# A change to a kernel

A Trainium2 kernel in raw Bass. Each change is traced through the code before it is run; then its result is given, and at the end why.

## The inputs

From the reference program:

~~~python
kernel_name = 'mk_lm_tower_d1_tok_ids512_r4_d8a1a0'
~~~

The reference program's inputs, by name, type and shape:

~~~text
x: int32 [2, 1024]
L0_tok_emb_table: float32 [50257, 128]
L0_tok_gate_table: float32 [50257, 1]
L0_tok_expert_w: float32 [5, 128, 128]
L0_tok_expert_b: float32 [5, 128]
L0_attn_A_log: float32 [2, 128, 16]
L0_attn_W_B: float32 [2, 128, 16]
L0_attn_b_B: float32 [2, 16]
L0_attn_W_C: float32 [2, 128, 16]
L0_attn_b_C: float32 [2, 16]
L0_attn_W_dt: float32 [2, 128, 128]
L0_attn_b_dt: float32 [2, 128]
L0_attn_D_skip: float32 [2, 128]
L0_attn_W_mix: float32 [2, 128, 128]
L0_attn_b_mix: float32 [2, 128]
L0_attn_ln_g: float32 [2, 128]
L0_attn_ln_b: float32 [2, 128]
L0_attn_W_dec: float32 [128, 128]
L0_attn_b_dec: float32 [128]
L0_ffn_Wr: float32 [128, 8]
L0_ffn_br: float32 [8]
L0_ffn_W1: float32 [8, 128, 512]
L0_ffn_b1: float32 [8, 512]
L0_ffn_W2: float32 [8, 512, 128]
L0_ffn_b2: float32 [8, 128]
~~~

## The kernel

This version passes the check below. Parts that the changes do not touch are left out, as marked.

~~~python
import concourse.bass as bass
from concourse import mybir
from contextlib import ExitStack
F32, BF16 = mybir.dt.float32, mybir.dt.bfloat16
I32, U32 = mybir.dt.int32, mybir.dt.uint32
ALU = mybir.AluOpType
ACT = mybir.ActivationFunctionType
AX = mybir.AxisListType
class Chain:
    def __init__(self, engine, semaphore):
        self.engine, self.semaphore, self.count = engine, semaphore, 0
    def mark(self, instruction):
        instruction.then_inc(self.semaphore, 1)
        self.count += 1
        return self.count
    def need(self, count):
        self.engine.wait_ge(self.semaphore, count)
    def link(self, instruction):
        self.need(self.mark(instruction))
def tower_kernel(nc, ids, emb_gate, tok_w, tok_b, A_log, W_B, b_B, W_C, b_C, W_dt, b_dt,
                 D_skip, W_mix, b_mix, ln_g, ln_b, W_dec, b_dec, Wr, br, W1, b1, W2, b2, out):
    P = 128
    VOCAB, D = emb_gate.shape[0], emb_gate.shape[1] - 1
    NT = ids.shape[1]
    T = NT * P
    NSEQ, L = 2, T // 2
    NL = A_log.shape[1]
    NS = A_log.shape[2]
    ET = tok_w.shape[1]
    NE = Wr.shape[1]
    FF = W1.shape[2]
    FC = FF // P
    TOPK = 2
    CAP = -(-5 * T * TOPK // (4 * NE))
    ROWS = NE * CAP
    ST = CAP // P
    HALF = 512
    TPG = HALF // D
    NG = NT // TPG
    NPH = NL * NSEQ
    GU = 4
    NQ = NS // GU
# ... lines 43 to 52 stand in the diff
        def sb(name, shape, dt=F32):
            return ctx.enter_context(nc.sbuf_tensor(name, shape, dt))
        def sem(name):
            return ctx.enter_context(nc.semaphore(name))
        ident = sb("ident", [P, P])
        iota_d = sb("iota_d", [P, P])
        sel = sb("sel", [P, NS, P], BF16)
        tri = sb("tri", [P, P], BF16)
        ones_bf = sb("ones_bf", [P, P], BF16)
        mean_w = sb("mean_w", [P, P])
        iota_e = sb("iota_e", [P, NE])
        iota_cap = sb("iota_cap", [P, NE])
        not_first = sb("not_first", [P, NE, NT])
# ... lines 66 to 75 left out
        wdec = sb("wdec", [P, D])
        bdec_bc = sb("bdec_bc", [P, D])
        wr = sb("wr", [P, NE])
        br_bc = sb("br_bc", [P, NE])
# ... lines 80 to 82 left out
        idf = sb("idf", [P, 2, NT])
# ... lines 84 to 88 left out
        tok = sb("tok", [P, NT, D])
        stats = sb("stats", [P, NT, 6])
        mv = sb("mv", [P, NT, 2])
        rstd = sb("rstd", [P, 3, NT])
        hT = [sb(f"hT{i}", [P, T]) for i in range(2)]
# ... lines 94 to 102 left out
        work = sb("work", [P, 2, L])
        big = sb("big", [P, NS, L])
        z = h_ring[:, 2:4, :].rearrange("p a b -> p (a b)").rearrange("p (j d) -> p j d", d=D)
        out_sb = h_ring[:, 0:2, :].rearrange("p a b -> p (a b)").rearrange("p (j d) -> p j d", d=D)
        ps = ctx.enter_context(nc.psum_tensor("ps", [P, 8 * HALF], F32))
        def bank(i, n=1):
            return ps[:, i * HALF:(i + n) * HALF]
        emb = big[:, 0:3, :].rearrange("p a b -> p (a b)")[:, 0:NT * (D + 1)].rearrange("p (j d) -> p j d", d=D + 1)
# ... lines 111 to 126 stand in the diff
        pr = sb("pr", [P, NT, NE])
        rmax = sb("rmax", [P, 4, NT])
        m8 = sb("m8", [P, NT, 8])
        i8 = sb("i8", [P, NT, 8], U32)
        i8f = sb("i8f", [P, NT, TOPK])
        ohk = [sb(f"ohk{k}", [P, NT, NE]) for k in range(TOPK)]
        routed = sb("routed", [P, NT, NE], BF16)
        cnt = sb("cnt", [P, NE, NT])
# ... lines 135 to 156 stand in the diff
            mean_ready bmix_mean folded masked xT_ready xT_copied biases_in biases_ready
# ... lines 158 to 166 stand in the diff
        w_in = [sem(f"w_in{i}") for i in range(2)]
        rows_in = [sem(f"rows_in{i}") for i in range(2)]
        rows_out = [sem(f"rows_out{i}") for i in range(2)]
        got = [sem(f"got{g}") for g in range(NG)]
        block = ctx.enter_context(nc.Block())
        def halves(ap):
            return [ap[:, h * HALF:(h + 1) * HALF] for h in range(2)]
        def tokens(p):
            return slice((p % NSEQ) * L, (p % NSEQ + 1) * L)
        def h_in(p):
            return hT[p // NSEQ % 2][:, tokens(p)]
        def h_out(p):
# ... lines 179 to 184 stand in the diff
                    piece()
            for q in range(NQ):
                n0 = GU * q
                if any(n in pieces for n in range(n0, n0 + GU - 1)):
# ... lines 189 to 195 left out
        H_RING, A_RING, G_RING = GU, GU, GU
        HID_RING, OUT_RING = 2, 1
        Y_LAG = 2
        PE_POST = (2, 4)
        PE_PREP = (9, 11)
        ACT_POST = (3, 5, 8, 10)
# ... lines 202 to 207 stand in the diff
        @block.sync
        def _(sp):
            sp.dma_start(ids_sb[:, :], ids).then_inc(ids_in, 16)
            sp.dma_start(tokw[:, :, :], tok_w).then_inc(tok_in, 16)
            sp.wait_ge(biases_zero, 1)
            for i in range(3):
                sp.dma_start(bc[32 * i:32 * i + 1, 0:ET * D], tok_b).then_inc(biases_in, 16)
# ... lines 215 to 220 left out
            for dst, src in loads:
                sp.dma_start(dst, src).then_inc(weights_in, 16)
            sp.wait_ge(wbc_zero, 2)
            for i, (w, b) in enumerate(((W_B, b_B), (W_B, b_B), (W_B, b_B), (W_C, b_C))):
                sp.dma_start(wbc[:, :, 32 * i:32 * i + NS], w).then_inc(wbc_in, 16)
                sp.dma_start(bbc[32 * i:32 * i + NS, :], b).then_inc(wbc_in, 16)
# ... lines 227 to 259 stand in the diff
                load_rows(i, i)
            with sp.Fori(0, NE // 2 - 1) as k:
                for i in range(2):
# ... lines 263 to 272 stand in the diff
                sp.dma_start(out[:, js, :], out_sb[:, js, :]).then_inc(out_stored, 16)
            sp.wait_ge(out_stored, 16 * NSEQ)
        @block.gpsimd
        def _(pool):
# ... lines 277 to 280 left out
            v.affine_select(ident[:, :], ident[:, :], [[-1, P]], ALU.not_equal, 1.0, 0, 1).then_inc(ident_ready, 1)
# ... lines 282 to 302 left out
            for p in range(NPH):
                def pair(n, q, i, behind):
                    pool.wait_ge(c_in[q], 16 * (p + 1))
                    for r in range(2):
                        u = NS * p + n + r
                        pool.wait_ge(scanned, A_RING + u + 1)
                        pool.wait_ge(y_added, u + 1)
                        v.tensor_tensor(g_ring[:, i + r, :], h_ring[:, i + r, :], big[:, n + r, :], ALU.mult)\
                            .then_inc(g_ready, 1)
# ... lines 312 to 331 stand in the diff
            own = Chain(act, chain_act)
            v.preload_act_table_set("natural_log_exp_and_others")
            act.wait_ge(weights_in, 16 * N_LOADS)
            own.link(v.activation(negA[:, :, :], negA[:, :, :], ACT.Exp))
            v.activation(negA[:, :, :], negA[:, :, :], ACT.Copy, scale=-1.0).then_inc(negA_ready, 1)
            def reciprocal_root(dst, var, tmp):
                own.link(v.activation(tmp, var, ACT.Ln, bias=eps_col[:, :]))
                return v.activation(dst, tmp, ACT.Exp, scale=-0.5)
# ... lines 340 to 344 left out
            def normalise(g):
                js = slice(TPG * g, TPG * (g + 1))
                act.wait_ge(var_ready, g + 1)
                reciprocal_root(rstd[:, 0, js], mv[:, js, 1], rstd[:, 1, js]).then_inc(rstd_ready, 1)
                act.wait_ge(shift_ready, g + 1)
                for j in range(TPG * g, TPG * (g + 1)):
                    last = v.activation(z[:, j, :], tok[:, j, :], ACT.Identity, bias=rstd[:, 2, j:j + 1],
                                        scale=rstd[:, 0, j:j + 1])
                last.then_inc(z_ready, 1)
# ... lines 354 to 390 left out
            def centre(p):
                l = p // NSEQ
                act.wait_ge(mixed, p + 1)
                v.activation(work[:, 0, :], two_banks(p), ACT.Square, bias=cols[:, 2, l:l + 1]).then_inc(squared, 1)
                v.activation(work[:, 1, :], two_banks(p), ACT.Identity, bias=cols[:, 2, l:l + 1]).then_inc(centred, 1)
            def root(p):
                act.wait_ge(var_psum, p + 1)
                reciprocal_root(two_banks(p), two_banks(p), two_banks(p)).then_inc(rstd_psum, 1)
            def scale_norm(p):
                l = p // NSEQ
# ... lines 401 to 406 stand in the diff
            for p in range(NPH):
                def pair(n, q, i, behind):
                    for r in range(2):
                        u = NS * p + n + r
                        act.wait_ge(scanned, u + 1)
                        nn = n + r
                        v.activation(a_ring[:, i + r, :], dt[:, p % 2, :], ACT.Exp,
                                     scale=negA[:, p // NSEQ, bass.ds(nn, 1)]).then_inc(a_ready, 1)
                        if r == 0:
                            behind(n)
                act.wait_ge(dt_ready, p + 1)
                pieces = {}
# ... lines 419 to 441 stand in the diff
                for f in range(FC):
                    act.wait_ge(hid_psum, FC * e + f + 1)
                    v.activation(hid[:, f, :].rearrange("p (a b) -> p a b", a=2),
                                 bank(2 * (f % 2), 2).rearrange("p (a b) -> p a b", a=2)[:, :, 0:CAP // 2],
                                 ACT.Gelu, bias=b1_sb[:, e, f:f + 1]).then_inc(hid_ready, 1)
        @block.vector
        def _(dve):
# ... lines 449 to 454 left out
            own.link(v.tensor_scalar(idf[:, 1, :], idf[:, 0, :], 0.0, float(VOCAB), ALU.is_lt, ALU.mult))
            own.link(v.tensor_tensor(idf[:, 0, :], idf[:, 0, :], idf[:, 1, :], ALU.add))
            own.link(v.tensor_scalar(idf[:, 0, :], idf[:, 0, :], 0.0, float(VOCAB - 1), ALU.max, ALU.min))
            v.tensor_copy(idx[:, :], idf[:, 0, :]).then_inc(idx_ready, 1)
            v.memset(bc[0:96, 0:ET * D], 0.0).then_inc(biases_zero, 1)
            v.memset(wbc[:, :, :], 0.0).then_inc(wbc_zero, 1)
# ... lines 461 to 466 stand in the diff
            v.memset(zero, 0.0).then_inc(zero_ready, 1)
            bias, first, left, second = bc[0:96, 0:ET * D], split[1][:, 0:ET * D], rest[:, 0:ET * D], part[:, 0:ET * D]
            dve.wait_ge(biases_in, 16 * 3)
            own.link(v.tensor_copy(first, bias))
            own.link(v.tensor_tensor(left, bias, first, ALU.subtract))
# ... lines 472 to 484 left out
            def gates(h):
                js = slice(h * NT // NSEQ, (h + 1) * NT // NSEQ)
# ... lines 487 to 518 left out
            def normalise(g, ready):
                dve.wait_ge(ready, g + 1)
                for j in range(TPG * g, TPG * (g + 1)):
                    last = v.tensor_scalar(z[:, j, :], tok[:, j, :], mv[:, j, 0:1], rstd[:, 0, j:j + 1],
                                           ALU.subtract, ALU.mult)
                return last
            def moments(g):
                for j in range(TPG * g, TPG * (g + 1)):
                    n = own.mark(v.bn_stats(stats[:, j, :], tok[:, j, :]))
                own.need(n)
                for j in range(TPG * g, TPG * (g + 1)):
                    last = v.bn_aggr(mv[:, j, :], stats[:, j, :])
                return last
# ... lines 532 to 552 left out
            def shift(g):
                dve.wait_ge(rstd_ready, g + 1)
                js = slice(TPG * g, TPG * (g + 1))
# ... lines 556 to 560 left out
            for g in range(NG):
# ... lines 562 to 565 left out
                moments(g).then_inc(var_ready, 1)
                if g == 0:
                    gates(1)
                    shift(0)
                if g + 2 < NG:
                    mask(g + 2)
# ... lines 572 to 577 stand in the diff
            def second_rest(p):
                dve.wait_ge(split_second, p + 1)
                v.tensor_copy(split[p % 2][32:64, :], part[32:64, :])
                own.link(v.tensor_tensor(rest[:, :], rest[:, :], part[:, :], ALU.subtract))
                v.tensor_copy(split[p % 2][64:96, :], rest[64:96, :]).then_inc(split_ready, 1)
            def normed(p):
                dve.wait_ge(rstd_psum, p + 1)
                v.tensor_tensor(two_banks(p), work[:, 1, :], two_banks(p), ALU.mult).then_inc(z_psum, 1)
# ... lines 586 to 591 stand in the diff
            dve.wait_ge(dt_parts, 1)
            own.link(v.tensor_tensor(dt[:, 0, :], work[:, 0, :], work[:, 1, :], ALU.add))
            v.tensor_tensor(du[:, 0, :], dt[:, 0, :], h_in(0), ALU.mult).then_inc(dt_ready, 1)
            for p in range(NPH):
                def pair(n, q, i, behind):
                    for r in range(2):
                        u = NS * p + n + r
                        dve.wait_ge(b_ready, u + 1)
                        v.tensor_tensor(bank(2 * r, 2), du[:, p % 2, :], bank(2 * r, 2), ALU.mult).then_inc(u_done, 1)
                    for r in range(2):
# ... lines 602 to 604 left out
                        dve.wait_ge(g_ready, u + 1)
                        v.tensor_tensor_scan(h_ring[:, i + r, :], a_ring[:, i + r, :], bank(2 * r, 2), 0.0,
                                             ALU.mult, ALU.add).then_inc(scanned, 1)
                        if r == 0:
                            behind(n)
                dve.wait_ge(dt_ready, p + 1)
                pieces = {}
# ... lines 612 to 696 stand in the diff
                for i in range(2):
                    e = 2 * k
                    rows_next(e + i + 1, 1 - i)
                    output(e + i, i)
            rows_next(NE - 1, 1)
# ... lines 702 to 708 stand in the diff
                                                     (tok if k == 0 else out_sb)[:, j, :], ALU.mult, ALU.add)
                        if k == 0:
                            n = own.mark(ins)
                        else:
                            ins.then_inc(out_ready, 1)
                    own.need(n)
        @block.tensor
        def _(pe):
            v = nc.tensor
            def mm(out_ap, lhsT, rhs, start=True, stop=True):
                return v.matmul(out_ap, lhsT, rhs, start=start, stop=stop)
            def wide(out_ap, lhsT, rhs, start=True, stop=True):
                for o, r in zip(halves(out_ap), halves(rhs)):
                    last = mm(o, lhsT, r, start, stop)
# ... lines 723 to 726 left out
            def transpose_x(g):
# ... lines 728 to 730 left out
                for q in range(TPG):
                    last = v.transpose(bank(0)[:, q * P:(q + 1) * P], xm[g % 2][:, q, :], ident[:, :])
# ... lines 733 to 773 left out
            def spread_b(p, n, r):
                pe.wait_ge(scanned, NS * p + n + 3)
                for h in range(2):
                    last = mm(bank(2 * r + h), sel[0:96, n, :], split[p % 2][:, h * HALF:(h + 1) * HALF])
                last.then_inc(b_ready, 1)
            def add_y(p, n):
# ... lines 780 to 782 left out
                pe.wait_ge(g_ready, H_RING + NS * p + n + 1)
                wide(two_banks(p), ident[:, :], g_ring[:, n % GU, :], False, n == NS - 1).then_inc(y_added, 1)
                if n == NS - 1:
                    pe.wait_ge(y_added, G_RING + NS * (p + 1))
                    pe.sem_inc(y_ready, 1)
            def mix(p):
                pe.wait_ge(gelu_done, p + 1)
                wide(two_banks(p), wmix[:, p // NSEQ, :], work[:, 0, :]).then_inc(mixed, 1)
            def variance(p):
# ... lines 792 to 797 stand in the diff
            pe.wait_ge(consts_ready, 1)
            project_bc(0)
# ... lines 800 to 803 left out
            for p in range(NPH):
                pieces = {}
# ... lines 806 to 811 stand in the diff
                for n in range(NS):
                    ahead, behind = NS * p + n + 2, NS * p + n - Y_LAG
                    if ahead < NS * NPH:
                        if ahead % NS == 0:
                            pe.wait_ge(split_ready, ahead // NS + 1)
                        spread_b(ahead // NS, ahead % NS, n % 2)
                    if behind >= 0:
                        add_y(behind // NS, behind % NS)
                    for piece in pieces.get(n, []):
# ... lines 821 to 856 stand in the diff
                pe.wait_ge(w_in[i], 16 * (e - i) + 32)
                for f in range(FC):
                    pe.wait_ge(hid_ready, FC * e + f + 1)
                    for h in range(2):
                        last = mm(bank(2 * (f % 2) + h)[:, 0:CAP // 2], w1b[i][:, f * P:(f + 1) * P],
                                  xeT[i][:, h * CAP // 2:(h + 1) * CAP // 2])
                    last.then_inc(hid_psum, 1)
            def outputs(e, i):
                pe.wait_ge(hid_ready, FC * e + FC + HID_RING)
                pe.wait_ge(out_copied, e + 1)
                for t in range(ST):
                    for f in range(FC):
                        last = mm(bank(6, 2)[:, t * D:(t + 1) * D], hid[:, f, t * P:(t + 1) * P], w2b[i][:, f, :],
# ... lines 870 to 883 left out
def kernel(x, L0_tok_emb_table, L0_tok_gate_table, L0_tok_expert_w, L0_tok_expert_b, L0_attn_A_log, L0_attn_W_B,
# ... lines 885 to 892 left out
    B, S = n(x).shape
    E, D, F = n(L0_ffn_W1).shape
# ... lines 895 to 916 left out
    got = r.results[0]["out"]
    return got.transpose(1, 0, 2).reshape(B, S, D)
~~~

## The check

Each version is built for the chip and then run in the instruction-level simulator with its race detector on. The run must end, and the outputs must be finite and agree with the reference within bounds. A version can fail by a data race, a semaphore race, a deadlock, NaN or inf, wrong values, a read of memory that it has not written, or a refusal by the build. The simulator fills memory that was never written with NaN and refuses most reads of bytes that still belong to an earlier tile.

## Change 1, to the kernel above

~~~diff
--- before.py
+++ after.py
@@ -43,10 +43,12 @@
     EPS = 1e-5
     STEP = D // ET
     EXACT = float(2 ** 23)
+    FAR = 4 * T
+    TPS = NT // NSEQ
     N_LOADS = 14
     assert ROWS % P == 0 and CAP % P == 0 and NS == 16
-    x_rows = nc.dram_tensor("x_rows", [ROWS, D], F32, kind="Internal").ap()
-    y_rows = nc.dram_tensor("y_rows", [ROWS, D], F32, kind="Internal").ap()
+    x_rows = nc.dram_tensor("x_rows", [ROWS, D + 2], F32, kind="Internal").ap()
+    y_tok = nc.dram_tensor("y_tok", [TOPK * T, D], F32, kind="Internal").ap()
     c_dram = nc.dram_tensor("c_dram", [NPH, NS, L], F32, kind="Internal").ap()
     ctx = ExitStack()
     with ctx:
@@ -111,16 +113,19 @@
         mk = big[:, 14, 0:HALF].rearrange("p (q d) -> p q d", d=D)
         xm = [big[:, 3, i * HALF:(i + 1) * HALF].rearrange("p (q d) -> p q d", d=D) for i in range(2)]
         xT = [big[:, 15, i * HALF:(i + 1) * HALF] for i in range(2)]
-        zero = big[:, 4:14, :].rearrange("p a b -> p (a b)")[:, 0:ROWS * D // P]
+        zero = big[:, 4:14, :].rearrange("p a b -> p (a b)")[:, 0:ROWS * (D + 2) // P]
         flat = big[:, :, :].rearrange("p a b -> p (a b)")
-        w1b = [flat[:, i * FF:(i + 1) * FF] for i in range(2)]
-        w2b = [flat[:, (2 + i) * FF:(3 + i) * FF].rearrange("p (c d) -> p c d", d=D) for i in range(2)]
-        o0 = 4 * FF
-        xb = [flat[:, o0 + i * CAP:o0 + (i + 1) * CAP].rearrange("p (t d) -> p t d", d=D) for i in range(2)]
-        xeT = [flat[:, o0 + (2 + i) * CAP:o0 + (3 + i) * CAP] for i in range(2)]
-        ob = [flat[:, o0 + (4 + i) * CAP:o0 + (5 + i) * CAP].rearrange("p (t d) -> p t d", d=D) for i in range(2)]
-        o1 = o0 + 6 * CAP
-        hid = flat[:, o1:o1 + FC * CAP].rearrange("p (f c) -> p f c", f=FC)
+        z2 = flat[:, 0:NT * (D + 2)].rearrange("p (j c) -> p j c", c=D + 2)
+        o0 = 3 * L
+        w1b = [flat[:, o0 + i * FF:o0 + (i + 1) * FF] for i in range(2)]
+        w2b = [flat[:, o0 + (2 + i) * FF:o0 + (3 + i) * FF].rearrange("p (c d) -> p c d", d=D) for i in range(2)]
+        o1, XW = o0 + 4 * FF, ST * (D + 2)
+        xb = [flat[:, o1 + i * XW:o1 + (i + 1) * XW].rearrange("p (t c) -> p t c", c=D + 2) for i in range(2)]
+        o2 = o1 + 2 * XW
+        xeT = [flat[:, o2 + i * CAP:o2 + (i + 1) * CAP] for i in range(2)]
+        ob = [flat[:, o2 + (2 + i) * CAP:o2 + (3 + i) * CAP].rearrange("p (t d) -> p t d", d=D) for i in range(2)]
+        o3 = o2 + 4 * CAP
+        hid = flat[:, o3:o3 + FC * CAP].rearrange("p (f c) -> p f c", f=FC)
         picked = [a_ring[:, 2 * k:2 * k + 2, :].rearrange("p a b -> p (a b)").rearrange("p (j d) -> p j d", d=D)
                   for k in range(TOPK)]
         lg = sb("lg", [P, NT, NE])
@@ -135,22 +140,24 @@
         cum = sb("cum", [P, NE, NT])
         pos = sb("pos", [P, NT, NE])
         slot = sb("slot", [P, NT, NE])
-        tmp = sb("tmp", [P, NT, NE])
+        tmp4 = [sb(f"tmp{i}", [P, NT // 2, NE]) for i in range(4)]
         wk = sb("wk", [P, TOPK, NT])
         posk = sb("posk", [P, TOPK, NT])
         keep = sb("keep", [P, TOPK, NT])
         slotk = sb("slotk", [P, TOPK, NT])
         into = sb("into", [P, TOPK, NT], U32)
-        outof = sb("outof", [P, TOPK, NT], U32)
+        is_second = sb("is_second", [P, ST])
+        dest = sb("dest", [P, ST])
+        dest_i = [sb(f"dest_i{i}", [P, ST], U32) for i in range(2)]
         (ids_in, tok_in, weights_in, wbc_in, wbc_zero, idx_ready, consts_ready, zero_ready, zeroed, negA_ready,
          filled, ident_ready, sel_ready, biases_zero, shift_ready,
          mean_ready, bmix_mean, folded, masked, xT_ready, xT_copied, biases_in, biases_ready,
          y_tok_ready, combined, var_ready, rstd_ready, z_ready, zT_ready, hT_ready,
          dt_psum, dt_parts, dt_ready, bc_psum, bc_ready, c_stored, split_first, split_second, split_ready,
          b_ready, a_ready, u_done, scanned, g_ready, y_added, y_ready, gelu_done, mixed, squared, centred, var_psum,
-         rstd_psum, z_psum, z_scaled, h_next, bdec_added, dec_psum, tok_done, var2_ready, rstd2_ready, z2_ready,
+         rstd_psum, z_psum, z_scaled, h_next, bdec_added, dec_psum, tok_done, var2_ready, rstd2_ready, shift2_ready, origin_ready, z2_ready,
          z2T_ready, z2T_copied, logits_ready, shifted, exped, counted, pos_ready, idx_made, scattered,
-         xeT_ready, xeT_copied, hid_psum, hid_ready, out_psum, out_copied, out_ready, out_stored,
+         xeT_ready, xeT_copied, hid_psum, hid_ready, out_psum, out_copied, second_ready, dest_sum, dest_ready, out_ready, out_stored,
          chain_dve, chain_pool, chain_act) = [sem(name) for name in """
             ids_in tok_in weights_in wbc_in wbc_zero idx_ready consts_ready zero_ready zeroed negA_ready
             filled ident_ready sel_ready biases_zero shift_ready
@@ -158,9 +165,9 @@
             y_tok_ready combined var_ready rstd_ready z_ready zT_ready hT_ready
             dt_psum dt_parts dt_ready bc_psum bc_ready c_stored split_first split_second split_ready
             b_ready a_ready u_done scanned g_ready y_added y_ready gelu_done mixed squared centred var_psum
-            rstd_psum z_psum z_scaled h_next bdec_added dec_psum tok_done var2_ready rstd2_ready z2_ready
+            rstd_psum z_psum z_scaled h_next bdec_added dec_psum tok_done var2_ready rstd2_ready shift2_ready origin_ready z2_ready
             z2T_ready z2T_copied logits_ready shifted exped counted pos_ready idx_made scattered
-            xeT_ready xeT_copied hid_psum hid_ready out_psum out_copied out_ready out_stored
+            xeT_ready xeT_copied hid_psum hid_ready out_psum out_copied second_ready dest_sum dest_ready out_ready out_stored
             chain_dve chain_pool chain_act""".split()]
         emb_in = [sem(f"emb_in{i}") for i in range(NSEQ)]
         c_in = [sem(f"c_in{q}") for q in range(NQ)]
@@ -179,6 +186,11 @@
             return hT[(p // NSEQ + 1) % 2][:, tokens(p)]
         def dt_banks(p):
             return two_banks(p if p else 1)
+        def decoded_bank(g):
+            return bank((4, 5, 0, 1)[g])
+        def z2T_bank(g):
+            return bank((4, 5, 2, 3)[g])
+        logits_bank, count_bank = bank(4), bank(5)
         def units_of(engine, pieces, pair):
             def behind(n):
                 for piece in pieces.get(n, []) if isinstance(n, int) else []:
@@ -202,6 +214,9 @@
         ACT_PREP = (13, 14, 15)
         DVE_POST = (6, 8)
         DVE_PREP = (11, 13)
+        PE_ROUTER = (11, 14, 15)
+        ACT_ROUTER = (13, 15)
+        DVE_ROUTER = (12, 13)
         POOL_DT = 14
         def two_banks(p):
             return bank(4 + 2 * (p % 2), 2)
@@ -227,33 +242,29 @@
             sp.wait_ge(zero_ready, 1)
             sp.wait_ge(emb_in[1], 16 * NT // NSEQ)
             sp.dma_start(x_rows.rearrange("(p n) d -> p (n d)", p=P), zero).then_inc(zeroed, 16)
+            sp.dma_start(y_tok.rearrange("(p n) d -> p (n d)", p=P), zero[:, 0:TOPK * T * D // P]).then_inc(zeroed, 16)
             for p in range(NPH):
                 sp.wait_ge(bc_ready, 2 * (p + 1))
                 sp.dma_start(c_dram[p, :, :], bc[96:96 + NS, :]).then_inc(c_stored, 16)
                 sp.wait_ge(c_stored, 16 * (p + 1))
                 if p == 0:
                     sp.wait_ge(hT_ready, NG)
-                    sp.wait_ge(zeroed, 16)
+                    sp.wait_ge(zeroed, 16 * 2)
                 for q in range(NQ):
                     if p > 0:
                         sp.wait_ge(g_ready, H_RING + NS * (p - 1) + GU * (q + 1))
                     sp.dma_start(big[:, GU * q:GU * (q + 1), :],
                                  c_dram[p:p + 1, GU * q:GU * (q + 1), :].broadcast_to([P, GU, L]))\
                         .then_inc(c_in[q], 16)
-            w1_v = W1.rearrange("d e f -> d e f")
-            rows_v = x_rows.rearrange("(e t p) d -> p e t d", p=P, e=NE)
-            out_v = y_rows.rearrange("(e t p) d -> p e t d", p=P, e=NE)
+            rows_v = x_rows.rearrange("(e t p) c -> p e t c", p=P, e=NE)
+            y_v = y_tok.rearrange("(k j p) d -> p k j d", p=P, k=TOPK)
             def load_weights(e, i):
-                sp.dma_start(w1b[i], w1_v[:, e, :]).then_inc(w_in[i], 16)
+                sp.dma_start(w1b[i], W1[:, e, :]).then_inc(w_in[i], 16)
                 sp.dma_start(w2b[i].rearrange("p c d -> p (c d)"), W2[:, e, :]).then_inc(w_in[i], 16)
             def load_rows(e, i):
                 sp.dma_start(xb[i], rows_v[:, e, :, :]).then_inc(rows_in[i], 16)
-            def store_rows(e, i):
-                sp.wait_ge(out_copied, OUT_RING + e + 1)
-                sp.dma_start(out_v[:, e, :, :], ob[i]).then_inc(rows_out[i], 16)
             sp.wait_ge(g_ready, H_RING + NS * NPH)
             for i in range(2):
-                sp.sem_inc(rows_out[i], 16)
                 load_weights(i, i)
             sp.wait_ge(scattered, 16 * TOPK * NT)
             for i in range(2):
@@ -263,10 +274,14 @@
                     e = 2 * k
                     sp.wait_ge(out_psum, e + i + 1)
                     load_weights(e + i + 2, i)
+                    sp.wait_ge(dest_ready, e + i + 1)
                     load_rows(e + i + 2, i)
-                    store_rows(e + i, i)
             for i in range(2):
-                store_rows(NE - 2 + i, i)
+                sp.wait_ge(rows_out[i], 16 + 16 * ST * NE // 2)
+            for g in range(NG):
+                js = slice(TPG * g, TPG * (g + 1))
+                for k in range(TOPK):
+                    sp.dma_start(picked[k][:, js, :], y_v[:, k, js, :]).then_inc(got[g], 16)
             for h in range(NSEQ):
                 sp.wait_ge(out_ready, NT // NSEQ * (h + 1))
                 js = slice(h * NT // NSEQ, (h + 1) * NT // NSEQ)
@@ -312,20 +327,26 @@
                         if r == 0:
                             behind(n)
                 units_of(pool, {POOL_DT: [lambda: step_size(p + 1)]} if p + 1 < NPH else {}, pair)
-            pool.wait_ge(zeroed, 16)
-            pool.wait_ge(idx_made, 2)
-            for k in range(TOPK):
-                for j in range(NT):
-                    v.indirect_dma_start(x_rows, bass.IndirectOffsetOnAxis(ap=into[:, k, j:j + 1], axis=0),
-                                         z[:, j, :], None, bounds_check=ROWS - 1, oob_is_err=False)\
-                        .then_inc(scattered, 16)
+            pool.wait_ge(g_ready, H_RING + NS * NPH)
+            v.iota(z2[:, :, D], [[P, NT]], -FAR, 1, allow_small_or_imprecise_dtypes=True).then_inc(origin_ready, 1)
+            pool.wait_ge(origin_ready, 1)
+            pool.wait_ge(zeroed, 16 * 2)
             for i in range(2):
-                pool.wait_ge(rows_out[i], 16 + 16 * NE // 2)
-            for j in range(NT):
+                pool.sem_inc(rows_out[i], 16)
+            for h in range(NSEQ):
+                pool.wait_ge(idx_made, h + 1)
                 for k in range(TOPK):
-                    v.indirect_dma_start(picked[k][:, j, :], None, y_rows,
-                                         bass.IndirectOffsetOnAxis(ap=outof[:, k, j:j + 1], axis=0))\
-                        .then_inc(got[j // TPG], 16)
+                    for j in range(h * TPS, (h + 1) * TPS):
+                        v.indirect_dma_start(x_rows, bass.IndirectOffsetOnAxis(ap=into[:, k, j:j + 1], axis=0),
+                                             z2[:, j, :], None, bounds_check=ROWS - 1, oob_is_err=False)\
+                            .then_inc(scattered, 16)
+            for e in range(NE):
+                pool.wait_ge(dest_ready, e + 1)
+                pool.wait_ge(out_copied, OUT_RING + e + 1)
+                for t in range(ST):
+                    v.indirect_dma_start(y_tok, bass.IndirectOffsetOnAxis(ap=dest_i[e % 2][:, t:t + 1], axis=0),
+                                         ob[e % 2][:, t, :], None, bounds_check=TOPK * T - 1, oob_is_err=False)\
+                        .then_inc(rows_out[e % 2], 16)
         @block.scalar
         def _(act):
             v = nc.scalar
@@ -401,6 +422,25 @@
                 act.wait_ge(z_psum, p + 1)
                 v.activation(two_banks(p), two_banks(p), ACT.Identity, bias=cols[:, 4, l:l + 1], scale=cols[:, 3, l:l + 1])\
                     .then_inc(z_scaled, 1)
+            def normalise_2(g):
+                js = slice(TPG * g, TPG * (g + 1))
+                act.wait_ge(var2_ready, g + 1)
+                reciprocal_root(rstd[:, 0, js], mv[:, js, 1], rstd[:, 1, js]).then_inc(rstd2_ready, 1)
+                act.wait_ge(shift2_ready, g + 1)
+                act.wait_ge(g_ready, H_RING + NS * (NPH - 1) + 3)
+                for j in range(TPG * g, TPG * (g + 1)):
+                    last = v.activation(z2[:, j, 0:D], tok[:, j, :], ACT.Identity, bias=rstd[:, 2, j:j + 1],
+                                        scale=rstd[:, 0, j:j + 1])
+                last.then_inc(z2_ready, 1)
+            def copy_z2T(g):
+                act.wait_ge(z2T_ready, g + 1)
+                if g == NG // 2:
+                    act.wait_ge(logits_ready, 1)
+                v.activation(work[:, g % 2, 0:HALF], z2T_bank(g), ACT.Copy).then_inc(z2T_copied, 1)
+            def exp_logits(h):
+                js = slice(h * TPS, (h + 1) * TPS)
+                act.wait_ge(shifted, h + 1)
+                v.activation(pr[:, js, :], lg[:, js, :], ACT.Exp).then_inc(exped, 1)
             b_and_c(0)
             second_part(0)
             softplus_parts(0)
@@ -419,23 +459,24 @@
                 if p > 0:
                     for n, piece in zip(ACT_POST, (gelu, centre, root, scale_norm)):
                         pieces.setdefault(n, []).append(lambda piece=piece: piece(p - 1))
+                else:
+                    pieces.setdefault(ACT_ROUTER[0], []).append(lambda: [normalise_2(g) for g in range(NG // 2)])
+                    pieces.setdefault(ACT_ROUTER[1], []).append(lambda: [copy_z2T(g) for g in range(NG // 2)])
                 if p + 1 < NPH:
                     for n, piece in zip(ACT_PREP, (b_and_c, second_part, softplus_parts)):
                         pieces.setdefault(n, []).append(lambda piece=piece: piece(p + 1))
                 units_of(act, pieces, pair)
             last = NPH - 1
+            exp_logits(0)
             gelu(last)
             centre(last)
             root(last)
             scale_norm(last)
-            for g in range(NG):
-                js = slice(TPG * g, TPG * (g + 1))
-                act.wait_ge(var2_ready, g + 1)
-                reciprocal_root(rstd[:, 0, js], mv[:, js, 1], rstd[:, 1, js]).then_inc(rstd2_ready, 1)
-                act.wait_ge(z2T_ready, g + 1)
-                v.activation(work[:, g % 2, 0:HALF], bank(2 + g % 2), ACT.Copy).then_inc(z2T_copied, 1)
-            act.wait_ge(shifted, 1)
-            v.activation(pr[:, :, :], lg[:, :, :], ACT.Exp).then_inc(exped, 1)
+            for g in range(NG // 2, NG):
+                normalise_2(g)
+            for g in range(NG // 2, NG):
+                copy_z2T(g)
+            exp_logits(1)
             act.sem_inc(hid_ready, HID_RING)
             v.preload_act_table_set("gelu_and_others")
             with act.Fori(0, NE) as e:
@@ -461,6 +502,7 @@
             v.memset(bbc[:, :], 0.0).then_inc(wbc_zero, 1)
             v.memset(mean_w[:, :], 1.0 / D)
             v.memset(not_first[:, :, :], 1.0)
+            own.mark(v.memset(cnt[:, :, :], 0.0))
             v.memset(ones_bf[:, :], 1.0)
             own.link(v.memset(sel[:, :, :], 0.0))
             v.memset(not_first[:, :, 0:1], 0.0).then_inc(filled, 1)
@@ -572,6 +614,8 @@
                 if g == 1:
                     shift(1)
             shift(NG - 1)
+            v.tensor_tensor(tok[:, :, :], tok[:, :, :], bdec_bc[:, None, :].broadcast_to([P, NT, D]), ALU.add)\
+                .then_inc(bdec_added, 1)
             def first_rest(p):
                 dve.wait_ge(bc_ready, 2 * (p + 1))
                 v.tensor_tensor(rest[:, :], bc[0:96, :], split[p % 2][:, :], ALU.subtract).then_inc(split_first, 1)
@@ -586,6 +630,81 @@
             def residual(p):
                 dve.wait_ge(z_scaled, p + 1)
                 v.tensor_tensor(h_out(p), two_banks(p), h_in(p), ALU.add).then_inc(h_next, 1)
+            def decoded(g):
+                js = slice(TPG * g, TPG * (g + 1))
+                dve.wait_ge(dec_psum, g + 1)
+                dve.wait_ge(bdec_added, 1)
+                v.tensor_tensor(tok[:, js, :], decoded_bank(g).rearrange("p (q d) -> p q d", d=D), tok[:, js, :],
+                                ALU.add).then_inc(tok_done, 1)
+                dve.wait_ge(tok_done, g + 1)
+                moments(g).then_inc(var2_ready, 1)
+            def shift_2(g):
+                js = slice(TPG * g, TPG * (g + 1))
+                dve.wait_ge(rstd2_ready, g + 1)
+                v.scalar_tensor_tensor(rstd[:, 2, js], mv[:, js, 0], -1.0, rstd[:, 0, js], ALU.mult, ALU.mult)\
+                    .then_inc(shift2_ready, 1)
+            def router(h):
+                js = slice(h * TPS, (h + 1) * TPS)
+                bc_e = lambda x: x[:, None, :].broadcast_to([P, TPS, NE])
+                bc_t = lambda x: x[:, :, None].broadcast_to([P, TPS, NE])
+                by_tile = lambda x: x.rearrange("p (j e) -> p j e", e=NE)
+                l_, p_ = lg[:, js, :], pr[:, js, :]
+                top, total, inverse, pair_sum = [rmax[:, i, js] for i in range(4)]
+                dve.wait_ge(logits_ready, h + 1)
+                own.link(v.tensor_tensor(l_, by_tile(logits_bank[:, h * TPS * NE:(h + 1) * TPS * NE]), bc_e(br_bc),
+                                         ALU.add))
+                own.link(v.tensor_reduce(top, l_, AX.X, ALU.max))
+                v.tensor_tensor(l_, l_, bc_t(top), ALU.subtract).then_inc(shifted, 1)
+                dve.wait_ge(exped, h + 1)
+                own.link(v.tensor_reduce(total, p_, AX.X, ALU.add))
+                own.link(v.reciprocal(inverse, total))
+                own.link(v.tensor_tensor(p_, p_, bc_t(inverse), ALU.mult))
+                for j in range(h * TPS, (h + 1) * TPS):
+                    n = own.mark(v.max(m8[:, j, :], pr[:, j, :]))
+                own.need(n)
+                for j in range(h * TPS, (h + 1) * TPS):
+                    n = own.mark(v.max_index(i8[:, j, :], m8[:, j, :], pr[:, j, :]))
+                own.need(n)
+                own.link(v.tensor_copy(i8f[:, js, :], i8[:, js, 0:TOPK]))
+                for k in range(TOPK):
+                    n = own.mark(v.tensor_tensor(ohk[k][:, js, :], bc_e(iota_e), bc_t(i8f[:, js, k]), ALU.is_equal))
+                own.need(n)
+                v.tensor_tensor(routed[:, js, :], ohk[0][:, js, :], ohk[1][:, js, :], ALU.add).then_inc(counted, 1)
+                dve.wait_ge(g_ready, H_RING + NS * (NPH - 1) + 3)
+                own.link(v.tensor_copy(z2[:, js, D + 1], i8f[:, js, 0]))
+                own.link(v.tensor_tensor(pair_sum, m8[:, js, 0], m8[:, js, 1], ALU.add))
+                own.link(v.tensor_scalar(pair_sum, pair_sum, 1e-9, None, ALU.add))
+                own.link(v.reciprocal(top, pair_sum))
+                for k in range(TOPK):
+                    n = own.mark(v.tensor_tensor(wk[:, k, js], m8[:, js, k], top, ALU.mult))
+                dve.wait_ge(pos_ready, h + 1)
+                own.link(v.tensor_copy(cnt[:, :, js], count_bank[:, NT * NE:NT * NE + TPS * NE]
+                                       .rearrange("p (j e) -> p e j", e=NE)))
+                own.link(v.tensor_tensor_scan(cum[:, :, :].rearrange("p e j -> p (e j)"),
+                                              not_first[:, :, :].rearrange("p e j -> p (e j)"),
+                                              cnt[:, :, :].rearrange("p e j -> p (e j)"), 0.0, ALU.mult, ALU.add))
+                own.link(v.tensor_tensor(cum[:, :, js], cum[:, :, js], cnt[:, :, js], ALU.subtract))
+                own.link(v.tensor_tensor(pos[:, js, :], by_tile(count_bank[:, 0:TPS * NE]),
+                                         cum[:, :, js].rearrange("p e j -> p j e"), ALU.add))
+                own.link(v.tensor_tensor(slot[:, js, :], pos[:, js, :], bc_e(iota_cap), ALU.add))
+                for i, (k, src, dst_) in enumerate((k, src, dst_) for k in range(TOPK)
+                                                   for src, dst_ in ((pos, posk), (slot, slotk))):
+                    own.mark(v.tensor_tensor(tmp4[i][:, :, :], ohk[k][:, js, :], src[:, js, :], ALU.mult))
+                own.need(own.count)
+                for i, (k, dst_) in enumerate((k, dst_) for k in range(TOPK) for dst_ in (posk, slotk)):
+                    own.mark(v.tensor_reduce(dst_[:, k, js], tmp4[i][:, :, :], AX.X, ALU.add))
+                own.need(own.count)
+                own.link(v.tensor_scalar(keep[:, :, js], posk[:, :, js], float(CAP), None, ALU.is_lt))
+                own.link(v.tensor_scalar(posk[:, :, js], keep[:, :, js], -float(2 * ROWS), float(2 * ROWS),
+                                         ALU.mult, ALU.add))
+                own.link(v.tensor_tensor(posk[:, :, js], posk[:, :, js], slotk[:, :, js], ALU.add))
+                v.tensor_copy(into[:, :, js], posk[:, :, js]).then_inc(idx_made, 1)
+                own.link(v.tensor_tensor(wk[:, :, js], wk[:, :, js], keep[:, :, js], ALU.mult))
+                own.link(v.tensor_tensor(total, wk[:, 0, js], wk[:, 1, js], ALU.add))
+                own.link(v.tensor_scalar(total, total, 1e-9, None, ALU.add))
+                own.link(v.reciprocal(inverse, total))
+                for k in range(TOPK):
+                    own.link(v.tensor_tensor(wk[:, k, js], wk[:, k, js], inverse, ALU.mult))
             dve.sem_inc(scanned, A_RING)
             first_rest(0)
             second_rest(0)
@@ -612,85 +731,40 @@
                 if p > 0:
                     for n, piece in zip(DVE_POST, (normed, residual)):
                         pieces.setdefault(n, []).append(lambda piece=piece: piece(p - 1))
+                else:
+                    pieces.setdefault(DVE_ROUTER[0], []).append(lambda: [decoded(g) for g in range(NG // 2)])
+                    pieces.setdefault(DVE_ROUTER[1], []).append(lambda: [shift_2(g) for g in range(NG // 2)])
                 if p + 1 < NPH:
                     for n, piece in zip(DVE_PREP, (first_rest, second_rest)):
                         pieces.setdefault(n, []).append(lambda piece=piece: piece(p + 1))
                 units_of(dve, pieces, pair)
+            router(0)
             normed(NPH - 1)
-            own.link(v.tensor_tensor(tok[:, :, :], tok[:, :, :], bdec_bc[:, None, :].broadcast_to([P, NT, D]), ALU.add))
             residual(NPH - 1)
-            for g in range(NG):
-                js = slice(TPG * g, TPG * (g + 1))
-                dve.wait_ge(dec_psum, g + 1)
-                own.link(v.tensor_tensor(tok[:, js, :], bank(g % 2).rearrange("p (q d) -> p q d", d=D), tok[:, js, :],
-                                         ALU.add))
-                v.memset(idf[:, 1, 0:1], 0.0).then_inc(tok_done, 1)
-                moments(g).then_inc(var2_ready, 1)
-                if g:
-                    normalise(g - 1, rstd2_ready).then_inc(z2_ready, 1)
-            normalise(NG - 1, rstd2_ready).then_inc(z2_ready, 1)
-            bc_e = lambda x: x[:, None, :].broadcast_to([P, NT, NE])
-            bc_t = lambda x: x[:, :, None].broadcast_to([P, NT, NE])
-            logits = bank(4)[:, 0:NT * NE].rearrange("p (j e) -> p j e", e=NE)
-            dve.wait_ge(logits_ready, 1)
-            own.link(v.tensor_tensor(lg[:, :, :], logits, bc_e(br_bc), ALU.add))
-            own.link(v.tensor_reduce(rmax[:, 0, :], lg[:, :, :], AX.X, ALU.max))
-            v.tensor_tensor(lg[:, :, :], lg[:, :, :], bc_t(rmax[:, 0, :]), ALU.subtract).then_inc(shifted, 1)
-            dve.wait_ge(exped, 1)
-            own.link(v.tensor_reduce(rmax[:, 1, :], pr[:, :, :], AX.X, ALU.add))
-            own.link(v.reciprocal(rmax[:, 2, :], rmax[:, 1, :]))
-            own.link(v.tensor_tensor(pr[:, :, :], pr[:, :, :], bc_t(rmax[:, 2, :]), ALU.mult))
-            for j in range(NT):
-                n = own.mark(v.max(m8[:, j, :], pr[:, j, :]))
-            own.need(n)
-            for j in range(NT):
-                n = own.mark(v.max_index(i8[:, j, :], m8[:, j, :], pr[:, j, :]))
-            own.need(n)
-            own.link(v.tensor_copy(i8f[:, :, :], i8[:, :, 0:TOPK]))
-            for k in range(TOPK):
-                n = own.mark(v.tensor_tensor(ohk[k][:, :, :], bc_e(iota_e), bc_t(i8f[:, :, k]), ALU.is_equal))
-            own.need(n)
-            v.tensor_tensor(routed[:, :, :], ohk[0][:, :, :], ohk[1][:, :, :], ALU.add).then_inc(counted, 1)
-            own.link(v.tensor_tensor(rmax[:, 3, :], m8[:, :, 0], m8[:, :, 1], ALU.add))
-            own.link(v.tensor_scalar(rmax[:, 3, :], rmax[:, 3, :], 1e-9, None, ALU.add))
-            own.link(v.reciprocal(rmax[:, 0, :], rmax[:, 3, :]))
-            for k in range(TOPK):
-                own.link(v.tensor_tensor(wk[:, k, :], m8[:, :, k], rmax[:, 0, :], ALU.mult))
-            dve.wait_ge(pos_ready, 1)
-            by_e = lambda x: x.rearrange("p (j e) -> p e j", e=NE)
-            own.link(v.tensor_copy(cnt[:, :, :], by_e(bank(6)[:, 0:NT * NE])))
-            own.link(v.tensor_tensor_scan(cum[:, :, :].rearrange("p e j -> p (e j)"),
-                                          not_first[:, :, :].rearrange("p e j -> p (e j)"),
-                                          cnt[:, :, :].rearrange("p e j -> p (e j)"), 0.0, ALU.mult, ALU.add))
-            own.link(v.tensor_tensor(cum[:, :, :], cum[:, :, :], cnt[:, :, :], ALU.subtract))
-            own.link(v.tensor_tensor(pos[:, :, :], bank(5)[:, 0:NT * NE].rearrange("p (j e) -> p j e", e=NE),
-                                     cum[:, :, :].rearrange("p e j -> p j e"), ALU.add))
-            own.link(v.tensor_tensor(slot[:, :, :], pos[:, :, :], bc_e(iota_cap), ALU.add))
-            for k in range(TOPK):
-                for src, dst in ((pos, posk), (slot, slotk)):
-                    own.link(v.tensor_tensor(tmp[:, :, :], ohk[k][:, :, :], src[:, :, :], ALU.mult))
-                    own.link(v.tensor_reduce(dst[:, k, :], tmp[:, :, :], AX.X, ALU.add))
-            own.link(v.tensor_scalar(keep[:, :, :], posk[:, :, :], float(CAP), None, ALU.is_lt))
-            own.link(v.tensor_scalar(posk[:, :, :], keep[:, :, :], -float(2 * ROWS), float(2 * ROWS), ALU.mult, ALU.add))
-            own.link(v.tensor_tensor(posk[:, :, :], posk[:, :, :], slotk[:, :, :], ALU.add))
-            v.tensor_copy(into[:, :, :], posk[:, :, :]).then_inc(idx_made, 1)
-            own.link(v.tensor_scalar(slotk[:, :, :], slotk[:, :, :], float(ROWS - 1), None, ALU.min))
-            v.tensor_copy(outof[:, :, :], slotk[:, :, :]).then_inc(idx_made, 1)
-            own.link(v.tensor_tensor(wk[:, :, :], wk[:, :, :], keep[:, :, :], ALU.mult))
-            own.link(v.tensor_tensor(rmax[:, 0, :], wk[:, 0, :], wk[:, 1, :], ALU.add))
-            own.link(v.tensor_scalar(rmax[:, 0, :], rmax[:, 0, :], 1e-9, None, ALU.add))
-            own.link(v.reciprocal(rmax[:, 1, :], rmax[:, 0, :]))
-            for k in range(TOPK):
-                own.link(v.tensor_tensor(wk[:, k, :], wk[:, k, :], rmax[:, 1, :], ALU.mult))
+            for g in range(NG // 2, NG):
+                decoded(g)
+            for g in range(NG // 2, NG):
+                shift_2(g)
+            router(1)
             dve.sem_inc(out_copied, OUT_RING)
             dve.wait_ge(xeT_ready, 1)
             v.tensor_copy(xeT[0], bank(4, 2)[:, 0:CAP]).then_inc(xeT_copied, 1)
             def rows_next(e, i):
                 dve.wait_ge(xeT_ready, e + 1)
                 v.tensor_copy(xeT[i], bank(4, 2)[:, 0:CAP]).then_inc(xeT_copied, 1)
+            def destinations(e, i):
+                dve.wait_ge(rows_in[i], 8 * (e - i) + 16)
+                dve.wait_ge(rows_out[i], 8 * ST * (e - i) + 16)
+                v.tensor_scalar(is_second[:, :], xb[i][:, :, D + 1], iota_e[:, bass.ds(e, 1)], float(T),
+                                ALU.not_equal, ALU.mult).then_inc(second_ready, 1)
+                dve.wait_ge(second_ready, e + 1)
+                v.scalar_tensor_tensor(dest[:, :], xb[i][:, :, D], float(FAR), is_second[:, :], ALU.add, ALU.add)\
+                    .then_inc(dest_sum, 1)
+                dve.wait_ge(dest_sum, e + 1)
+                v.tensor_copy(dest_i[i][:, :], dest[:, :]).then_inc(dest_ready, 1)
             def output(e, i):
+                destinations(e, i)
                 dve.wait_ge(out_psum, e + 1)
-                dve.wait_ge(rows_out[i], 8 * (e - i) + 16)
                 v.tensor_tensor(ob[i], bank(6, 2)[:, 0:CAP].rearrange("p (t d) -> p t d", d=D),
                                 b2_bc[:, bass.ds(e, 1), :].broadcast_to([P, ST, D]), ALU.add).then_inc(out_copied, 1)
             with dve.Fori(0, NE // 2 - 1) as k:
@@ -702,7 +776,7 @@
             for i in range(2):
                 output(NE - 2 + i, i)
             for g in range(NG):
-                dve.wait_ge(got[g], 16 * TOPK * TPG)
+                dve.wait_ge(got[g], 16 * TOPK)
                 for k in range(TOPK):
                     for j in range(TPG * g, TPG * (g + 1)):
                         ins = v.scalar_tensor_tensor(out_sb[:, j, :], picked[k][:, j, :], wk[:, k, j:j + 1],
@@ -792,6 +866,33 @@
                 pe.wait_ge(squared, p + 1)
                 pe.wait_ge(centred, p + 1)
                 wide(two_banks(p), mean_w[:, :], work[:, 0, :]).then_inc(var_psum, 1)
+            def decode(h):
+                pe.wait_ge(h_next, NPH - NSEQ + h + 1)
+                for g in range(NG // 2 * h, NG // 2 * (h + 1)):
+                    for q in range(TPG):
+                        j = TPG * g + q
+                        last = mm(decoded_bank(g)[:, q * D:(q + 1) * D], hT[NL % 2][:, j * P:(j + 1) * P], wdec[:, :])
+                    last.then_inc(dec_psum, 1)
+            def transpose_z2(h):
+                for g in range(NG // 2 * h, NG // 2 * (h + 1)):
+                    pe.wait_ge(z2_ready, g + 1)
+                    for q in range(TPG):
+                        last = v.transpose(z2T_bank(g)[:, q * P:(q + 1) * P], z2[:, TPG * g + q, 0:D], ident[:, :])
+                    last.then_inc(z2T_ready, 1)
+            def logits(h):
+                for g in range(NG // 2 * h, NG // 2 * (h + 1)):
+                    pe.wait_ge(z2T_copied, g + 1)
+                    for q in range(TPG):
+                        j = TPG * g + q
+                        last = mm(logits_bank[:, j * NE:(j + 1) * NE], work[:, g % 2, q * P:(q + 1) * P], wr[:, :])
+                last.then_inc(logits_ready, 1)
+            def positions(h):
+                pe.wait_ge(counted, h + 1)
+                if h:
+                    pe.wait_ge(idx_made, h)
+                r_ = routed[:, h * TPS:(h + 1) * TPS, :].rearrange("p j e -> p (j e)")
+                mm(count_bank[:, 0:TPS * NE], tri[:, :], r_)
+                mm(count_bank[:, NT * NE:NT * NE + TPS * NE], ones_bf[:, :], r_).then_inc(pos_ready, 1)
             pe.sem_inc(y_added, G_RING)
             pe.wait_ge(hT_ready, NG)
             pe.wait_ge(wbc_in, 16 * 8)
@@ -806,6 +907,9 @@
                 if p > 0:
                     for n, piece in zip(PE_POST, (mix, variance)):
                         pieces.setdefault(n, []).append(lambda piece=piece: piece(p - 1))
+                else:
+                    for n, piece in zip(PE_ROUTER, (decode, transpose_z2, logits)):
+                        pieces.setdefault(n, []).append(lambda piece=piece: piece(0))
                 if p + 1 < NPH:
                     for n, piece in zip(PE_PREP, (project_bc, project_dt)):
                         pieces.setdefault(n, []).append(lambda piece=piece: piece(p + 1))
@@ -821,36 +925,15 @@
                         piece()
             for n in range(NS - Y_LAG, NS):
                 add_y(NPH - 1, n)
+            positions(0)
             mix(NPH - 1)
             variance(NPH - 1)
-            pe.wait_ge(h_next, NPH)
-            for g in range(NG):
-                if g >= 2:
-                    pe.wait_ge(tok_done, g - 1)
-                for q in range(TPG):
-                    j = TPG * g + q
-                    last = mm(bank(g % 2)[:, q * D:(q + 1) * D], hT[NL % 2][:, j * P:(j + 1) * P], wdec[:, :])
-                last.then_inc(dec_psum, 1)
-            for g in range(NG):
-                pe.wait_ge(z2_ready, g + 1)
-                if g >= 2:
-                    pe.wait_ge(z2T_copied, g - 1)
-                for q in range(TPG):
-                    last = v.transpose(bank(2 + g % 2)[:, q * P:(q + 1) * P], z[:, TPG * g + q, :], ident[:, :])
-                last.then_inc(z2T_ready, 1)
-                pe.wait_ge(z2T_copied, g + 1)
-                for q in range(TPG):
-                    j = TPG * g + q
-                    last = mm(bank(4)[:, j * NE:(j + 1) * NE], work[:, g % 2, q * P:(q + 1) * P], wr[:, :])
-            last.then_inc(logits_ready, 1)
-            pe.wait_ge(counted, 1)
-            r_ = routed[:, :, :].rearrange("p j e -> p (j e)")
-            mm(bank(5)[:, 0:NT * NE], tri[:, :], r_)
-            mm(bank(6)[:, 0:NT * NE], ones_bf[:, :], r_).then_inc(pos_ready, 1)
+            for piece in (decode, transpose_z2, logits, positions):
+                piece(1)
             def rows_in_(e, i):
                 pe.wait_ge(rows_in[i], 8 * (e - i) + 16)
                 for t in range(ST):
-                    last = v.transpose(bank(4, 2)[:, t * P:(t + 1) * P], xb[i][:, t, :], ident[:, :])
+                    last = v.transpose(bank(4, 2)[:, t * P:(t + 1) * P], xb[i][:, t, 0:D], ident[:, :])
                 last.then_inc(xeT_ready, 1)
             def hidden(e, i):
                 pe.wait_ge(xeT_copied, e + 1)
~~~

### Trace

1. Hunk walk.
- Constants and DRAM: `FAR = 4 * T` and `TPS` are new. `x_rows` gets `D + 2` columns, and `y_tok` of `TOPK * T` rows replaces `y_rows`.
- Views: `zero` widens, `z2` is new on `flat[:, 0:NT * (D + 2)]`, and the expert buffers move to start at `o0 = 3 * L`.
- Tiles: `tmp4`, `is_second`, `dest` and `dest_i` are added; `tmp` and `outof` go.
- Semaphores: `shift2_ready origin_ready second_ready dest_sum dest_ready` are added to both lists.
- Bank helpers: `decoded_bank`, `z2T_bank`, `logits_bank`, `count_bank`.
- Schedules: `PE_ROUTER = (11, 14, 15)`, `ACT_ROUTER = (13, 15)`, `DVE_ROUTER = (12, 13)`.
- SP: zeroes `y_tok`, waits 32 on `zeroed`, drops `store_rows`, and loads `picked` by plain DMA.
- Pool: iota into `z2`, scatters per half, then expert outputs scattered into `y_tok`.
- ACT: `normalise_2`, `copy_z2T`, `exp_logits`, in pieces of the first phase and in a tail.
- DVE: an early `bdec_added`, `decoded`, `shift_2`, `router(h)`, `destinations`.
- PE: `decode`, `transpose_z2`, `logits`, `positions`, in pieces of the first phase and in a tail.

2. Sizes. `decoded_bank` and `z2T_bank` have four entries and `bank(4, 2)` spans a phase of L columns, so NG = 4. A 128-row transpose fills `q * P`, so D = 128, TPG = 4, NT = 16, T = 2048, L = 1024. NSEQ = 2 gives NPH = 2 * NL, which is at least 2. Phase p accumulates y in `bank(4 + 2 * (p % 2), 2)`: banks 4 and 5 for p = 0, banks 6 and 7 for p = 1.

3. Space. `z2` takes 16 * 130 = 2080 columns of `flat`, under `o0 = 3072`. With NE = 8, CAP = 640 and ROWS = 5120; `zero` is 5120 * 130 / 128 = 5200 columns, inside its 10240. `y_tok` needs 4096 * 128 / 128 = 4096 of those. `count_bank` uses columns up to 128 + 64 = 192 of 512. These sums close, NE being an assumption.

4. Where do the router pieces run? On PE the text is `if p > 0:` followed by mix and variance for `p - 1`, then `else:` with `pieces.setdefault(n, []).append(lambda piece=piece: piece(0))`. The `else` is taken only at p = 0. ACT and DVE have the same shape. So `decode(0)` is a piece of phase 0 at n = 11, DVE's `decoded` one of phase 0 at n = 12, and ACT's `normalise_2` one of phase 0 at n = 13.

5. What does `decode(0)` need? It begins `pe.wait_ge(h_next, NPH - NSEQ + h + 1)`. For NPH = 2 that is `h_next >= 1`; for a larger NPH it is more. The printed increment is in `residual(p)`: `v.tensor_tensor(h_out(p), two_banks(p), h_in(p), ALU.add).then_inc(h_next, 1)`. Its callers are DVE's `DVE_POST = (6, 8)` pieces under `if p > 0`, calling `piece(p - 1)`, and the tail `residual(NPH - 1)`. Hence `residual(0)` comes at phase 1, n = 8, on DVE.

6. By hand, PE in phase 0. At n = 0 it issues `spread_b(0, 2, 0)`. At n = 11 it issues `spread_b` for ahead = 13 and `add_y(0, 9)`, then runs `decode(0)` and stops on `h_next >= 3` (NPH = 4) with h_next at 0. PE's program stream goes no further: no ahead = 14, no add_y(10), no mix(0).

7. By hand, DVE in phase 0. Behind the scan of n = 12 stands `decoded(0)`, which starts `dve.wait_ge(dec_psum, g + 1)`, that is dec_psum >= 1. The only increment is `last.then_inc(dec_psum, 1)` in `decode`, behind PE's stopped wait. DVE therefore cannot reach phase 1 n = 8 and `residual(0)`. Even without this piece, the pair at n = 14 needs `b_ready >= 15`, and PE has given 14 at most. The cycle is PE on h_next, with DVE's waits on dec_psum and b_ready in front of every `residual`, and neither engine can get past.

8. Could an omitted line raise h_next early? No printed line does so, and such a line cannot be judged. A second place tests this independently. `normalise_2` on ACT in phase 0 has `act.wait_ge(g_ready, H_RING + NS * (NPH - 1) + 3)`, which with NPH = 4 is 4 + 48 + 3 = 55. All of phase 0 yields at most 4 + 16 = 20 by the form of the other waits, such as `H_RING + NS * NPH` for the end. Values from 21 on are Pool's products for phase 1 and later, and the first of them need phase 1 scans using `a_ring`. ACT writes phase 1's `a_ring` only after leaving phase 0. So ACT waits for its own later work, whatever starts h_next.

9. Is the placement also at odds with banks? `decode(0)` writes `decoded_bank(0)` and `decoded_bank(1)`, banks 4 and 5. At phase 0, n = 11 those hold `two_banks(0)`, where `add_y` is still accumulating through n = 15. That would destroy y(0), but the wait in step 5 halts PE before the write, so it is never reached. In the last phase the y banks are 6 and 7, and 4 and 5 would be free after `residual(NPH - 2)`.

10. Remaining places. Pool's iota into `z2[:, :, D]` waits `g_ready >= H_RING + NS * NPH`, after every reader of `big`. In `destinations`, `rows_in[i] >= 8 * (e - i) + 16` gives 16 for e = 0 and 32 for e = 2, matching one load each. `rows_out[i] >= 8 * ST * (e - i) + 16` gives 16, then 16 + 16 * ST, matching the initial `pool.sem_inc` plus ST scatters. The scatter count `16 * TOPK * NT` equals two halves of 2 * 8. `FAR` plus an origin of -8192 + row gives the token, and a zeroed padding row gives at least 8192, beyond `TOPK * T - 1` = 4095, so it is skipped. `got[g] >= 32` matches two plain loads. Nothing here fails ahead of step 7.

11. Weighing. The deadlock is certain on every schedule, since each engine's waits stand in its own program order. The Trainium skill's hang page names an unsatisfiable set of semaphore waits as a usual cause of a hang. The bank overwrite of step 9 ranks behind it because it is never issued. The forecast is a run that stops in phase 0, with PE on `h_next` and ACT on `var2_ready`.

Verdict before the run: it deadlocks (chance of passing: 2 in 100).

### Result

The version failed with a data race.

~~~text
RaceCondition: Single-core race (core 0)
READ(tok) without proper synchronization with prior op WRITE(tok) which is DVE instruction #215, but this READ is only synchronized with DVE instructions through #214.
Prior Instruction I-2259 : DVE TensorTensor out=[dt.float32@tok_set:[[2048, 128], [1, 2048]]] in=[dt.float32@tok_set:[[2048, 128], [1, 2048]], dt.float32@bdec_bc_set:[[128, 128], [0, 16], [1, 128]]] op=AluOpType.add  update:S[bdec_added]++1
Current Instruction I-1313 : ACT Activation wait:S[shift_ready]>=4 out=[dt.float32@h_ring_set+3584:[[4096, 128], [1, 128]]] in=[dt.float32@tok_set+1536:[[2048, 128], [1, 128]], dt.float32@rstd_set+44:[[48, 128], [1, 1]], dt.float32@rstd_set+12:[[48, 128], [1, 1]], 0] func=ActivationFunctionType.Identity 
~~~

## Trying a fix

The write is the early `tok` plus `bdec_bc` add, I-2259, DVE #215. The read is ACT's first `normalise`, I-1313: column 1536 = 12 * 128, so token tile 12 of group 3. Its `shift_ready` >= 4 comes from `shift(NG - 1)`, likely #214, just before the add, so ACT may read changed tiles. The change moved the add ahead of the phases. DVE must first see `z_ready` reach NG, which ACT posts after its last group's reads; this keeps the add early. The trace's deadlock (steps 5 to 8) also stands: `else` puts router pieces in phase 0, although they need `h_next` from `residual(NPH - 2)` and `g_ready` from the last phase. All three lists belong in the last phase, where banks 4 and 5 are free.

~~~diff
--- before.py
+++ after.py
@@ -460,5 +460,5 @@
                     for n, piece in zip(ACT_POST, (gelu, centre, root, scale_norm)):
                         pieces.setdefault(n, []).append(lambda piece=piece: piece(p - 1))
-                else:
+                if p == NPH - 1:
                     pieces.setdefault(ACT_ROUTER[0], []).append(lambda: [normalise_2(g) for g in range(NG // 2)])
                     pieces.setdefault(ACT_ROUTER[1], []).append(lambda: [copy_z2T(g) for g in range(NG // 2)])
@@ -615,4 +615,5 @@
                     shift(1)
             shift(NG - 1)
+            dve.wait_ge(z_ready, NG)
             v.tensor_tensor(tok[:, :, :], tok[:, :, :], bdec_bc[:, None, :].broadcast_to([P, NT, D]), ALU.add)\
                 .then_inc(bdec_added, 1)
@@ -732,5 +733,5 @@
                     for n, piece in zip(DVE_POST, (normed, residual)):
                         pieces.setdefault(n, []).append(lambda piece=piece: piece(p - 1))
-                else:
+                if p == NPH - 1:
                     pieces.setdefault(DVE_ROUTER[0], []).append(lambda: [decoded(g) for g in range(NG // 2)])
                     pieces.setdefault(DVE_ROUTER[1], []).append(lambda: [shift_2(g) for g in range(NG // 2)])
@@ -908,5 +909,5 @@
                     for n, piece in zip(PE_POST, (mix, variance)):
                         pieces.setdefault(n, []).append(lambda piece=piece: piece(p - 1))
-                else:
+                if p == NPH - 1:
                     for n, piece in zip(PE_ROUTER, (decode, transpose_z2, logits)):
                         pieces.setdefault(n, []).append(lambda piece=piece: piece(0))
~~~

The wait puts all four groups of ACT reads before the add, and ACT needs no later DVE work to post them. In the last phase `residual(NPH - 2)` at n = 8 precedes `decode(0)` at n = 11, `spread_b` is issued ahead of each router piece, and `g_ready` >= 55 is reachable. The remaining risk is a left-out line that posts `z_ready` differently, or a later fault among the expert scatters that the race hid. Recounting those waits found none. Chance of passing: 77 in 100.

The patched version stopped with an error in the simulator.

~~~text
RuntimeError: Attempt to update semaphore #196 rows_out0 in software dma but it must start at 0 and instead its value is 16
~~~

### A second try, on top of the first

The first try's race no longer shows, and the run reaches a fault it hid: a software DMA may first update a semaphore only while it is 0, and `rows_out0` holds 16. Change 1 brings this about. Pool's `pool.sem_inc(rows_out[i], 16)` comes before its own scatters, which now post `rows_out`; earlier, SP's plain `store_rows` posted it, so a seed was admissible. The seed only satisfies the first waits. Without it, `destinations` needs 8 * ST * (e - i), which is 0 for the first expert of each ring and 16 * ST for the next, and SP's end wait needs 16 * ST * NE / 2. The other scatter semaphore, `scattered`, has no printed seed. No ordering rests on the seed: `rows_in`, waited just before, follows SP's `g_ready` and `scattered` waits.

~~~diff
--- before.py
+++ after.py
@@ -278,5 +278,5 @@
                     load_rows(e + i + 2, i)
             for i in range(2):
-                sp.wait_ge(rows_out[i], 16 + 16 * ST * NE // 2)
+                sp.wait_ge(rows_out[i], 16 * ST * NE // 2)
             for g in range(NG):
                 js = slice(TPG * g, TPG * (g + 1))
@@ -332,6 +332,4 @@
             pool.wait_ge(origin_ready, 1)
             pool.wait_ge(zeroed, 16 * 2)
-            for i in range(2):
-                pool.sem_inc(rows_out[i], 16)
             for h in range(NSEQ):
                 pool.wait_ge(idx_made, h + 1)
@@ -756,5 +754,5 @@
             def destinations(e, i):
                 dve.wait_ge(rows_in[i], 8 * (e - i) + 16)
-                dve.wait_ge(rows_out[i], 8 * ST * (e - i) + 16)
+                dve.wait_ge(rows_out[i], 8 * ST * (e - i))
                 v.tensor_scalar(is_second[:, :], xb[i][:, :, D + 1], iota_e[:, bass.ds(e, 1)], float(T),
                                 ALU.not_equal, ALU.mult).then_inc(second_ready, 1)
~~~

`rows_out` now begins at 0 and only scatters raise it, ST times 16 per expert, so both waits ask for exactly what earlier experts post. The first wait is for 0 and passes at once; the first write of `ob` still follows `rows_in` and `out_psum`. No new cycle arises, since each seeded count falls by the same 16. The remaining risk is a fault in the expert loop or the final gather that has not yet run. Chance of passing: 80 in 100.

The patched version passed the check.

The patched version passed, so the race, the seeded `rows_out` and any halt are gone in the simulator; it was not run on a chip. It cures the faults and keeps the change's plan, giving up only a start of the add before ACT's last reads and the router pieces' place in phase 0. Moving the router lists was not tested alone, so no run shows the deadlock. That #214 is `shift(NG - 1)` stayed a marked guess. The second try's "so a seed was admissible" rests on the check, which accepted the seed under SP's plain DMAs.

## Why change 1 failed

The rule that decides the race, from the Trainium skill's architecture page, is that engines run independently and only a semaphore orders them. `shift_ready` lets ACT's last group of reads start; the signal that they are over is `z_ready`, and the failing version's add waited for neither.

Before the change the add stood after `normed(NPH - 1)`. That piece's wait on `rstd_psum` is met by ACT's `root`, queued behind all of these reads (whose calls stand in left-out lines) on a strict-FIFO engine. On a chip, `z` could take in `b_dec` too early, giving wrong values (not run).

The second fault has its own rule: the Trainium skill's DMA page asks that a DMA's semaphore be 0 at its first DMA use.

The trace in hindsight. Step 1 listed "an early `bdec_added`", but no later step visited it. Listing the readers of `tok` at the new place would have shown ACT's `normalise` with its `z_ready` increment, and no printed wait on it between `shift(NG - 1)` and the add.

Step 10 counted the `pool.sem_inc` on `rows_out` into its sums and found them matching. The sums did match; what it missed is that a scatter may not start from a seeded semaphore. Its list of "Remaining places" left out the add, whose race lies in the prologue, ahead of step 7.

Step 11 ranked the deadlock first because it is certain, but that did not make it first met, so its forecast of a halt in phase 0 was not what the run gave.

Steps 4 to 8 still hold on the printed code: the `else` puts `decode(0)` in phase 0, where no printed line raises `h_next`. No run showed that deadlock, since the detector stopped first. The patched version has `if p == NPH - 1` on ACT, DVE and PE, so `residual(NPH - 2)` at n = 8 precedes `decode` at n = 11. The same edit removes step 9's bank overlap.

To carry over. When a write to a buffer is moved earlier, list every other engine's reads of that buffer still pending at the new place and find the wait on their completion. A wait that only starts those reads does not protect them, and prologue faults should be ranked before faults in later loops. Wherever a DMA posts a semaphore, check its starting value as well as its counts, and check it again when the semaphore passes to a software DMA.
